# A change to a kernel

A Trainium2 kernel in raw Bass. Each change is traced through the code before it is run; then its result is given, and at the end why.

## The inputs

From the reference program:

~~~python
kernel_name = 'mk_gnn_preln_d2_gnn_r32_54ad1f'
~~~

The reference program's inputs, by name, type and shape:

~~~text
x: float32 [3125, 128]
src: int32 [100000]
dst: int32 [100000]
edge_attr_64: float32 [100000, 64]
edge_weight: float32 [100000]
edge_weight_n2: float32 [100000]
L0_gnn_cond: float32 [2]
L0_gnn_U_W: float32 [3, 128, 322]
L0_gnn_U_b: float32 [3, 128]
L0_gnn_Wih: float32 [3, 384, 128]
L0_gnn_Whh: float32 [3, 384, 128]
L0_gnn_bih: float32 [3, 384]
L0_gnn_bhh: float32 [3, 384]
L1_gnn_decay_lam: float32 [1]
~~~

## The kernel

This version passes the check below. Parts that the changes do not touch are left out, as marked.

~~~python
import concourse.bass as bass
from concourse import mybir
from contextlib import ExitStack
N, E, F, FE = 3125, 100000, 128, 64
ROUNDS = 3
P = 128
HI = -(-N // P)
NP = HI * P
WD = 7
KEYS = WD * HI
WPB = 8
BD = WPB * WD
BCOLS = HI * BD
NBLK = -(-N // BD)
ND = NBLK * BD
NWIN = NBLK * WPB
QUAD = 4
STEP = 2
TAKE = STEP * P
WT = 4
WPT = NWIN // WT
NCH = -(-E // P)
CT = -(-NCH // P)
NCP = CT * P
FULLCH = E // P
REC = 5
NODST = 4095
BIG = 1024.0
NBODY = NBLK // 2
WPTURN = 2 * WPB
QPB = WPTURN // QUAD
GE = 512
GJ = GE // P
SETS = 4
ERING = 7
GROUP_AT = (0, 1, 4, 7, 9, 11, 13)
FURTHER_AT = 2
NG = NBODY * ERING
GT = 2
GPT = NG // GT
FULLG = E // GE
GTAIL = E - FULLG * GE
EARLY = sum(u <= FURTHER_AT for u in GROUP_AT)
FIRST = 2 * BD
FIRST_FROM = FURTHER_AT + 1
SW = 32
EA = FE + 1
HB = 7
HALF = HB * BD
NHALF = NBLK // HB
NSUP = NHALF // 2
EPS = 1e-5
assert NG == FULLG + 1 and TAKE >= KEYS
def build(nc, x, src, dst, edge_attr, dt_in, norm_in, cond, U_W, U_b, Wih, Whh, bih, bhh, lam, out):
    f32, bf16, i32 = mybir.dt.float32, mybir.dt.bfloat16, mybir.dt.int32
    f16 = mybir.dt.float16
    ALU, ACT, AX = mybir.AluOpType, mybir.ActivationFunctionType, mybir.AxisListType
    ctx = ExitStack()
    with ctx:
        def sb(name, shape, dt=f32):
            return ctx.enter_context(nc.sbuf_tensor(name, shape, dt))
        def pb(name, shape):
            return ctx.enter_context(nc.psum_tensor(name, shape, f32))
        def sem(name):
            return ctx.enter_context(nc.semaphore(name))
        mat_dram = nc.dram_tensor("mat_dram", [NBLK, 2, P, BCOLS], f32, kind="Internal").ap()
        rec_dram = nc.dram_tensor("rec_dram", [NCP * P, REC], f32, kind="Internal").ap()
        dst_dram = nc.dram_tensor("dst_dram", [NCP, P], i32, kind="Internal").ap()
        ident = sb("ident", [P, P])
        ones = sb("ones", [P, P])
        x_nat = sb("x_nat", [P, HI, F])
        h_nat = sb("h_nat", [P, HI, F])
        hT = sb("hT", [P, NP])
# ... lines 74 to 78 left out
        TABW = WPTURN + NWIN
# ... lines 80 to 94 left out
        AREA = 2 * HB * BCOLS
        area = sb("area", [P, AREA])
        def carve(at, cols, dt=f32):
            v = area[:, at:at + cols]
            return v if dt == f32 else v.bitcast(dt)
        ROW = CT * P
        def take_rows(at, dt=f32, t=CT, e=P):
            return carve(at, t * e, dt).rearrange("p (t e) -> p t e", t=t)
# ... lines 103 to 110 left out
        NDIAG = 2 * CT + GT
# ... lines 112 to 137 left out
        def take(cols, dt=f32):
            nonlocal at
            v = carve(at, cols, dt)
            at += cols
            return v
        hot = [[take(STEP * P // 2, bf16).rearrange("p (j c) -> p j c", j=STEP) for _ in range(4)] for _ in range(SETS)]
        KP = KEYS + 1
# ... lines 145 to 164 left out
        agg = [sb(f"agg{c}", [P, HALF]) for c in range(2)]
        gate = sb("gate", [P, 4, HALF])
        wnat = ebuf[:, :, :, :].rearrange("p a b c -> p (a b c)")
        unat = wnat[:, 0:2 * F + FE + 2]
# ... lines 169 to 174 left out
        wts = sb("wts", [P, 9, F])
        bank = [pb(f"bank{i}", [P, 512]) for i in range(8)]
        psWin, psE, psX, psFirst = bank[0:4], bank[4:6], bank[6], bank[7]
        psXC, psXW = psX[:, 0:KEYS], psX[:, KEYS:2 * KEYS]
        psP, psM, psR, psZ, psI, psH, psT = bank[0:2], bank[2], bank[3], bank[4], bank[5], bank[6], bank[7]
        const_ready = sem("const_ready")
        pad_ready = sem("pad_ready")
# ... lines 182 to 235 left out
        deg_spread = sem("deg_spread")
        deg_out = sem("deg_out")
        strm_in = [sem(f"strm_in{c}") for c in range(2)]
        prod_done = sem("prod_done")
        prod_out = sem("prod_out")
        hdeg_ready = sem("hdeg_ready")
        msg_done = sem("msg_done")
        agg_ready = sem("agg_ready")
        gates_done = sem("gates_done")
        rz_ready = sem("rz_ready")
        cand_in = sem("cand_in")
        cand_ready = sem("cand_ready")
        gru_step = sem("gru_step")
        h_ready = sem("h_ready")
        w_in = sem("w_in")
        w_prep = sem("w_prep")
        w_turned = sem("w_turned")
        w_ready = sem("w_ready")
        t_done = sem("t_done")
        t_out = sem("t_out")
        res_ready = sem("res_ready")
        out_stored = sem("out_stored")
        AHEAD = 2
        NTB = -(-HI // 4)
        MOST = NCH * WPTURN + ERING * (N // SW)
        def batch(b):
            return 4 * b, min(4, HI - 4 * b)
        def wait(eng, s, v):
            if not (isinstance(v, int) and v <= 0):
                eng.wait_ge(s, v)
        def entry_regs(eng, name):
            return [eng.alloc_register(f"{name}_entry{n}") for n in range(QUAD)]
        def read4(eng, regs, row, most):
            eng.load(regs, row)
            return [eng.snap(g, min_val=0, max_val=most) for g in regs]
        block = ctx.enter_context(nc.Block())
        @block.sync
        def _(sp):
            sp.wait_ge(pad_ready, 2)
            whole = (CT - 1) * P * P
            k = FULLCH - (CT - 1) * P
            for rows, dram in ((rowDst, dst), (rowSrc, src), (rowDt, dt_in), (rowNorm, norm_in)):
                sp.dma_start(rows[:, 0:CT - 1, :],
                             dram[0:whole].rearrange("(t p e) -> p t e", p=P, e=P)).then_inc(rows_in, 16)
                sp.dma_start(rows[0:k, CT - 1, :],
                             dram[whole:whole + k * P].rearrange("(p e) -> p e", e=P)).then_inc(rows_in, 16)
                sp.dma_start(rows[k:k + 1, CT - 1, 0:E - FULLCH * P],
                             dram[FULLCH * P:E].rearrange("(p e) -> p e", p=1)).then_inc(rows_in, 16)
            k = FULLG - GPT
# ... lines 285 to 292 left out
            sp.wait_ge(xpad_ready, 1)
            sp.dma_start(x_nat[:, 0:HI - 1, :],
                         x[0:(HI - 1) * P, :].rearrange("(t p) f -> p t f", p=P)).then_inc(x_in, 16)
            sp.dma_start(x_nat[0:N - (HI - 1) * P, HI - 1, :], x[(HI - 1) * P:N, :]).then_inc(x_in, 16)
            sp.wait_ge(rows_in, 15 * 16)
            sp.dma_start(dst_dram.rearrange("(t p) e -> p t e", p=P), rowDst).then_inc(dst_stored, 16)
            def load_group(g, r, partitions=P):
                sp.dma_start(ebuf[0:partitions, r, :, 0:FE],
                             edge_attr[bass.ds(g * GE, partitions * GJ), :].rearrange("(p j) f -> p j f", j=GJ)
                             ).then_inc(e_in[r], 16)
# ... lines 303 to 309 left out
            def load_records(i, k):
                starts = read4(sp, regs, startTab[0:1, bass.ds(i * WPTURN + (WPTURN + k * QUAD), QUAD)], E + 2 * P)
                for v in range(QUAD):
                    sp.dma_start(recs[:, k * QUAD + v, :, :].rearrange("p j f -> p (j f)"),
                                 rec_dram[bass.ds(starts[v], TAKE), :].rearrange("(p j) f -> p (j f)", j=STEP)
                                 ).then_inc(rec_in[k], 16)
# ... lines 316 to 320 left out
            def further_records(i):
                any_further = sp.value_load(turnTab[0:1, bass.ds(i, 1)], min_val=0, max_val=MOST)
                with sp.If(any_further > 0):
                    span = read4(sp, regs, spanTab[0:1, bass.ds(i, 1), :], WPB)
                    for c in range(2):
                        with sp.If(span[2 * c + 1] > 0):
                            with sp.Fori(span[2 * c], span[2 * c + 1]) as v:
                                w = i * WPTURN + c * WPB + v
                                nx = sp.value_load(furtherTab[0:1, bass.ds(w, 1)], min_val=0, max_val=NCH)
                                with sp.If(nx > 0):
                                    xb = sp.value_load(beforeTab[0:1, bass.ds(w, 1)], min_val=0, max_val=NCH * NWIN)
                                    e0 = sp.value_load(startTab[0:1, bass.ds(w, 1)], min_val=0, max_val=E)
                                    with sp.Fori(0, nx) as n:
                                        sp.wait_ge(xhot_used, xb + n + AHEAD)
                                        at = nc.s_assert_within(e0 + n * P + TAKE, 0, NCP * P - P)
                                        sp.dma_start(xrec, rec_dram[bass.ds(at, P), :]).then_inc(xrec_in, 16)
            def store_turn(i, parity):
                sp.wait_ge(win_out, i * WPTURN + (WPTURN + SETS))
                sp.wait_ge(turn_ready, i + 2)
                b = i * 2 if isinstance(i, int) else nc.s_assert_within(i * 2, 0, NBLK - 2)
                sp.dma_start(mat_dram[bass.ds(b, 2), :, :, :].rearrange("o m p n -> p (o m) n"),
                             stage[parity].rearrange("p c m s d -> p (c m) (s d)")).then_inc(stored[parity], 16)
            def turn(i, parity, partitions, first=None):
                further_records(i)
                for k in range(QPB):
# ... lines 346 to 354 left out
                    load_records(i + 1, k)
                    for r in range(2 * k, min(2 * k + 2, ERING)):
                        sp.wait_ge(e_used, i * ERING + (max(r, EARLY) + 1))
                        load_group(i * ERING + ERING + r, r, partitions[r])
            with sp.Fori(0, NBODY // 2 - 1) as ii:
                turn(ii * 2, 0, [P] * ERING, first=ii)
                turn(ii * 2 + 1, 1, [P] * ERING)
# ... lines 362 to 367 left out
            sp.wait_ge(win_done, NWIN + SETS)
            sp.wait_ge(e_added, NG + AHEAD)
            sp.wait_ge(first_done, NBODY + 2)
            def load_weights(k):
                sp.dma_start(unat, U_W[k, :, :]).then_inc(w_in, 16)
                sp.dma_start(ihnat, Wih[k, :, :].rearrange("(g a) b -> a g b", a=P)).then_inc(w_in, 16)
                sp.dma_start(hhnat, Whh[k, :, :].rearrange("(g a) b -> a g b", a=P)).then_inc(w_in, 16)
                sp.dma_start(bnat[:, 0:1], U_b[k, :].rearrange("(a o) -> a o", o=1)).then_inc(w_in, 16)
                sp.dma_start(bnat[:, 1:4], bih[k, :].rearrange("(g a) -> a g", a=P), allow_slow_non_contiguous=True).then_inc(w_in, 16)
                sp.dma_start(bnat[:, 4:7], bhh[k, :].rearrange("(g a) -> a g", a=P), allow_slow_non_contiguous=True).then_inc(w_in, 16)
            def load_half(m, j, J, c):
                wait(sp, prod_done, J - 1)
                sp.dma_start(strm[c].rearrange("p b s d -> p b (s d)"),
                             mat_dram[bass.ds(j * HB, HB), m, :, :].rearrange("b p n -> p b n")
                             ).then_inc(strm_in[c], 16)
            load_weights(0)
            for k in range(1, ROUNDS + 1):
                m = 0 if k < ROUNDS else 1
                for c in range(2):
                    if k == 1 and c == 1:
                        sp.wait_ge(msg_done, NHALF)
                    load_half(m, c, k * NHALF + c, c)
                if k < ROUNDS:
                    sp.wait_ge(h_ready, k * NHALF + AHEAD)
                    load_weights(k)
                with sp.Fori(1, NSUP) as i:
                    for c in range(2):
                        load_half(m, i * 2 + c, i * 2 + (k * NHALF + c), c)
            for b in range(NTB):
                t0, n = batch(b)
                sp.wait_ge(res_ready, b + 1)
                if (t0 + n) * P <= N:
                    sp.dma_start(out[t0 * P:(t0 + n) * P, :].rearrange("(t p) f -> p t f", p=P),
                                 h_nat[:, t0:t0 + n, :]).then_inc(out_stored, 16)
                else:
                    sp.dma_start(out[t0 * P:N, :], h_nat[0:N - t0 * P, t0, :]).then_inc(out_stored, 16)
            sp.wait_ge(out_stored, 16 * NTB)
        @block.gpsimd
        def _(pool):
            def iota(out_ap, pattern, base=0, channel=0):
                return nc.gpsimd.iota(out_ap, pattern=pattern, base=base, channel_multiplier=channel,
                                      allow_small_or_imprecise_dtypes=True)
            nc.gpsimd.memset(x_nat[:, HI - 1, :], 0.0).then_inc(xpad_ready, 1)
            nc.gpsimd.memset(ident[:, :], 0.0).then_inc(const_ready, 1)
            nc.gpsimd.memset(ebuf[:, :, :, :], 1.0).then_inc(const_ready, 1)
            pool.wait_ge(const_ready, 1)
            nc.gpsimd.memset(ones[:, :], 1.0)
            nc.gpsimd.affine_select(out=ident[:, :], in_=ident[:, :], compare_op=ALU.not_equal, fill=1.0, base=0,
                                    pattern=[[-1, P]], channel_multiplier=1).then_inc(const_ready, 1)
            iota(iotaLo[:, :], [[1, P]])
            iota(iotaKey[:, :], [[1, KEYS]])
            iota(iotaS[:, :], [[1, SW]])
            iota(further[:, :], [[-SW, N // SW + 1]], base=-SW)
            iota(winLo[:, :], [[WPT * WD, WT]], channel=WD)
            iota(winHi[:, :], [[WPT * WD, WT]], base=WD - 1, channel=WD)
            iota(cLess[:, :], [[-1, NCP]], base=int(BIG))
            iota(cPlus[:, :], [[1, NCP]], base=1)
            nc.gpsimd.memset(zrow[:, :], 0.0).then_inc(const_ready, 1)
            iota(winBase[:, :], [[KEYS, TABW]], base=-KEYS * WPTURN)
            nc.gpsimd.memset(sumE[:, :], 0.0)
            nc.gpsimd.memset(eaw[:, :], 0.0).then_inc(const_ready, 1)
            pool.wait_ge(dst_stored, 16)
            pool.wait_ge(idx_ready, 1)
            for k in range(2):
                for q in range(WT):
                    nc.gpsimd.indirect_dma_start(
                        out=gath[0:WPT, k, q, :], out_offset=None, in_=dst_dram[:, :],
                        in_offset=bass.IndirectOffsetOnAxis(ap=rowIdx[0:WPT, k, q:q + 1], axis=0)).then_inc(gathered, 16)
            pool.wait_ge(tables_ready, 1)
            pool.wait_ge(rec_stored, 16)
            nc.gpsimd.memset(stage[1][:, :, 0, :, :], 0.0).then_inc(zeros_ready, 1)
            def per_row(w, j0, j1, f):
                return recs[:, w, j0:j1, f:f + 1].broadcast_to([P, j1 - j0, P])
            with pool.Fori(0, NBODY) as i:
                for u in range(WPTURN):
                    w, s = i * WPTURN + u, u % SETS
                    pool.wait_ge(hot0_ready, w + 1)
                    nc.gpsimd.tensor_tensor(hot[s][1][:, 0:1, :], hot[s][0][:, 0:1, :], per_row(u, 0, 1, 2), ALU.mult)
                    nc.gpsimd.tensor_tensor(hot[s][3], hot[s][0], per_row(u, 0, STEP, 4),
                                            ALU.mult).then_inc(hot3_ready, 1)
        @block.scalar
        def _(act):
            act.sem_inc(win_out, SETS)
            for parity in range(2):
                act.sem_inc(stored[parity], 16)
            act.sem_inc(rz_ready, AHEAD)
            act.wait_ge(lam_ready, 2)
            act.wait_ge(rows_in, 15 * 16)
# ... lines 456 to 465 left out
            def norm_apply(n):
                act.wait_ge(scale_ready, n)
                for t in range(HI):
                    nc.scalar.activation(h_nat[:, t, :], x_nat[:, t, :], ACT.Relu, bias=mscale[:, t:t + 1],
                                         scale=rstd[:, t:t + 1]).then_inc(norm_ready, 1)
            norm_apply(1)
            for b in range(NTB):
                t0, n = batch(b)
                act.wait_ge(t_done, b + 1)
                nc.scalar.copy(hT[:, t0 * P:(t0 + n) * P], bank[6 + b % 2][:, 0:n * P]).then_inc(t_out, 1)
            def window_out(i, parity, u):
                w, s, d = i * WPTURN + u, u % SETS, u % WPB * WD
                if u == 0:
                    act.wait_ge(stored[parity], i * 8 + (16 - parity * 8))
                    act.wait_ge(first_done, i + 1)
                act.wait_ge(win_done, w + (1 + SETS))
                nc.scalar.copy(stage[parity][:, u // WPB, :, :, d:d + WD],
                               psWin[s][:, 0:2 * KEYS].rearrange("p (m d s) -> p m s d", m=2, s=HI)).then_inc(win_out, 1)
            def first_sums_out(i):
                act.wait_ge(first_done, i + 1)
                nc.scalar.copy(firstAgg[:, bass.ds(i * FIRST, FIRST)], psFirst[:, 0:FIRST]).then_inc(first_out, 1)
# ... lines 487 to 505 left out
            act.wait_ge(tables_ready, 1)
            with act.Fori(0, NBODY // 2) as ii:
                turn(ii * 2, 0, first=ii)
                turn(ii * 2 + 1, 1)
            for before in (WPTURN - 2, WPTURN - 1):
                window_out(NBODY - 1, 1, before)
            for i in range(NBODY, NBODY + 2):
                first_sums_out(i)
            for j in range(NHALF):
                act.wait_ge(deg_spread, j + 1)
                nc.scalar.copy(degB[:, j * HALF:(j + 1) * HALF], bank[6 + j % 2][:, 0:HALF]).then_inc(deg_out, 1)
            def product_out(J, c):
                act.wait_ge(prod_done, J + 1)
                nc.scalar.copy(agg0[c][:, :], psP[c][:, 0:HALF]).then_inc(prod_out, 1)
            def message_out(J, c):
                act.wait_ge(msg_done, J + 1)
                nc.scalar.copy(agg[c][:, :], psM[:, 0:HALF]).then_inc(agg_ready, 1)
            def gates(J, c):
                act.wait_ge(gates_done, J + 1)
                act.wait_ge(h_ready, J + AHEAD)
                nc.scalar.activation(gate[:, 0, :], psR[:, 0:HALF], ACT.Sigmoid, bias=brz[:, 0:1])
                nc.scalar.activation(gate[:, 1, :], psZ[:, 0:HALF], ACT.Sigmoid, bias=brz[:, 1:2]).then_inc(rz_ready, 1)
                act.wait_ge(cand_in, J + 1 + AHEAD)
                nc.scalar.activation(gate[:, 2, :], gate[:, 3, :], ACT.Tanh, bias=bnat[:, 3:4]).then_inc(cand_ready, 1)
            for k in range(ROUNDS):
                for b in range(3):
                    act.wait_ge(w_turned, 3 * k + b + 1)
                    nc.scalar.copy(wts[:, 3 * b:3 * b + 3, :],
                                   bank[3 + b][:, 0:3 * F].rearrange("p (g c) -> p g c", g=3)).then_inc(w_ready, 1)
                J = k * NHALF
                if k == 0:
                    act.sem_inc(prod_out, NHALF)
                else:
                    product_out(J, 0)
                    product_out(J + 1, 1)
                message_out(J, 0)
                with act.Fori(1, NSUP) as i:
                    for c in range(2):
                        if k > 0:
                            product_out(i * 2 + (J + c), c)
                        message_out(i * 2 + (J + c - 1), 1 - c)
                        gates(i * 2 + (J + c - 2), c)
                J += NHALF
                message_out(J - 1, 1)
                gates(J - 2, 0)
                gates(J - 1, 1)
                if k < ROUNDS - 1:
                    for b in range(NTB):
                        t0, n = batch(b)
                        act.wait_ge(t_done, NTB * (k + 1) + b + 1)
                        nc.scalar.copy(h_nat[:, t0:t0 + n, :],
                                       bank[6 + b % 2][:, 0:n * P].rearrange("p (t f) -> p t f", f=F)).then_inc(t_out, 1)
            act.wait_ge(var_ready, 2)
            nc.scalar.activation(rstd[:, :], mv[:, :, 1], ACT.Sqrt).then_inc(std_ready, 1)
            norm_apply(2)
            with act.Fori(0, NSUP) as i:
                for c in range(2):
                    act.wait_ge(prod_done, i * 2 + (ROUNDS * NHALF + c + 1))
                    nc.scalar.copy(hT[:, bass.ds(i * (2 * HALF) + c * HALF, HALF)], psP[c][:, 0:HALF]).then_inc(prod_out, 1)
        @block.vector
        def _(dve):
            steps = [0]
            def link(ins):
                steps[0] += 1
                ins.then_inc(step_done, 1)
                dve.wait_ge(step_done, steps[0])
            dve.sem_inc(e_added, AHEAD)
            dve.sem_inc(ex_added, AHEAD)
            dve.sem_inc(h_ready, AHEAD)
            dve.sem_inc(cand_in, AHEAD)
            nc.vector.memset(rowDst, NODST)
            nc.vector.memset(rowSrc, 0)
            nc.vector.memset(rowG, NODST).then_inc(pad_ready, 1)
            nc.vector.memset(rowDt, 0.0)
            nc.vector.memset(rowNorm, 0.0).then_inc(pad_ready, 1)
            dve.wait_ge(small_in, 32)
# ... lines 582 to 584 left out
            dve.wait_ge(rows_in, 15 * 16)
            nc.vector.tensor_reduce(chMM[:, 0, :], rowDst, AX.X, ALU.min)
            nc.vector.tensor_reduce(chMM[:, 1, :], rowDst, AX.X, ALU.max)
            nc.vector.tensor_single_scalar(rowLoI, rowSrc, P - 1, ALU.bitwise_and).then_inc(int_ready, 1)
            dve.wait_ge(int_ready, 1)
            dve.wait_ge(const_ready, 3)
            def diagonal(n, value, size):
                nc.vector.tensor_scalar(diag[0:size, n, 0:size], ident[0:size, 0:size], value, None,
                                        ALU.mult).then_inc(diag_ready, 1)
            for k in range(2):
                for t in range(CT):
                    diagonal(k * CT + t, chMM[:, k, t:t + 1], P)
            for k, dest in enumerate((chMinB, chMaxB)):
                dve.wait_ge(diag_spread, CT * (k + 1))
                nc.vector.tensor_copy(dest[:, 0:512], bank[2 * k][:, :])
                nc.vector.tensor_copy(dest[:, 512:NCP], bank[2 * k + 1][:, 0:NCP - 512]).then_inc(spread_out, 1)
            dve.wait_ge(spread_out, 2)
            dve.wait_ge(const_ready, 4)
            W, C = slice(0, WPT), slice(0, NCH)
# ... lines 604 to 612 left out
            link(nc.vector.tensor_scalar(loHi[W, 0, :], loHi[W, 0, :], -1.0, BIG, ALU.mult, ALU.add))
            link(nc.vector.tensor_scalar(loHi[W, 0, :], loHi[W, 0, :], float(NCH), None, ALU.min))
            link(nc.vector.tensor_scalar(loHi[W, 1, :], loHi[W, 1, :], -1.0, 0.0, ALU.add, ALU.max))
            nc.vector.tensor_copy(rowIdx[W, :, :], loHi[W, :, :]).then_inc(idx_ready, 1)
# ... lines 617 to 619 left out
            for q in range(3):
# ... lines 621 to 624 left out
                if q < 2:
                    dve.wait_ge(part_ready, q + 1)
                    link(nc.vector.tensor_tensor(rowW, rowW, wbf[q], ALU.subtract))
            def tile_stats(t0, t1):
                for t in range(t0, t1):
                    last = nc.vector.bn_stats(stats[:, t, :], x_nat[:, t, :])
                return last
            def norm_stats():
                for t in range(HI):
                    last = nc.vector.bn_aggr(mv[:, t, :], stats[:, t, :])
                link(last)
                nc.vector.tensor_scalar(mv[:, :, 1], mv[:, :, 1], EPS, None, ALU.add).then_inc(var_ready, 1)
            def norm_scale(n):
                dve.wait_ge(std_ready, n)
                link(nc.vector.reciprocal(rstd[:, :], rstd[:, :]))
                nc.vector.scalar_tensor_tensor(mscale[:, :], mv[:, :, 0], -1.0, rstd[:, :], ALU.mult,
                                               ALU.mult).then_inc(scale_ready, 1)
            dve.wait_ge(x_in, 32)
            link(tile_stats(0, HI))
            norm_stats()
            nc.vector.tensor_reduce(gMM[0:GPT, 0, :], rowG[0:GPT], AX.X, ALU.min)
            nc.vector.tensor_reduce(gMM[0:GPT, 1, :], rowG[0:GPT], AX.X, ALU.max)
            link(nc.vector.tensor_copy(rowGf[0:GPT], rowG[0:GPT]))
            link(nc.vector.tensor_scalar(gMM[0:GPT], gMM[0:GPT], float(N - 1), None, ALU.min))
            for t in range(GT):
                diagonal(2 * CT + t, gMM[0:GPT, 0, t:t + 1], GPT)
# ... lines 651 to 680 left out
            R = [rowTab[:, n, :] for n in range(5)]
            G = [rowTab[:, n, 0:NG] for n in (4, 1, 2, 3)]
            link(nc.vector.memset(startTab[:, 0:WPTURN], 0))
            nc.vector.tensor_copy(startTab[:, WPTURN:TABW], bank[0][0:1, 0:NWIN]).then_inc(starts_ready, 1)
            nc.vector.tensor_copy(R[1], bank[1][0:1, 0:NWIN])
            nc.vector.tensor_copy(G[0], bank[2][0:1, 0:NG])
# ... lines 687 to 717 left out
            def rows_of(ap):
                return ap.rearrange("p (j o) -> p j o", o=1).broadcast_to([P, GJ, SW])
            along = iotaS[:, :].rearrange("p (o c) -> p o c", o=1).broadcast_to([P, GJ, SW])
            def quad_keys(i, k):
                dve.wait_ge(rec_in[k], i * (QUAD * 16) + QUAD * 16)
                sl = slice(k * QUAD, (k + 1) * QUAD)
                base = winBase[:, bass.ds(i * WPTURN + (WPTURN + k * QUAD), QUAD)]
                nc.vector.tensor_tensor(keyrel[:, sl, :], recs[:, sl, :, 1],
                                        base.rearrange("p (w o) -> p w o", o=1).broadcast_to([P, QUAD, STEP]),
                                        ALU.subtract).then_inc(keyrel_ready, 1)
                dve.wait_ge(keyrel_ready, i * QPB + (k + 1))
# ... lines 729 to 741 left out
            def further_edges(i, parity):
                span = read4(dve, span_regs, spanTab[0:1, bass.ds(i, 1), :], WPB)
                for c in range(2):
                    with dve.If(span[2 * c + 1] > 0):
                        with dve.Fori(span[2 * c], span[2 * c + 1]) as v:
                            w = i * WPTURN + c * WPB + v
                            nx = dve.value_load(furtherTab[0:1, bass.ds(w, 1)], min_val=0, max_val=NCH)
                            with dve.If(nx > 0):
                                xb = dve.value_load(beforeTab[0:1, bass.ds(w, 1)], min_val=0, max_val=NCH * NWIN)
                                with dve.Fori(0, nx) as n:
# ... lines 752 to 759 left out
                                    nc.vector.tensor_scalar(xkey[:, 0:KEYS], iotaKey[:, :], xkeyrel, None,
                                                            ALU.is_equal).then_inc(xhot_ready, 1)
                                    dve.wait_ge(xhot_used, xb + n + 1 + AHEAD)
                                    dve.wait_ge(win_out, i * WPTURN + SETS)
                                    for m, ps in enumerate((psXC, psXW)):
# ... lines 765 to 769 left out
            def group_rel(g):
                return dstG[:, bass.ds(g, 1), :].rearrange("p o j -> p (o j)")
            def further_groups(i):
                for r in range(ERING):
                    g = i * ERING + r
                    nx = dve.value_load(grpFurther[0:1, bass.ds(g, 1)], min_val=0, max_val=N // SW)
                    with dve.If(nx > 0):
                        xb = dve.value_load(grpBefore[0:1, bass.ds(g, 1)], min_val=0, max_val=NG * (N // SW))
                        d0 = dve.value_load(grpFirst[0:1, bass.ds(i, 1), r:r + 1], min_val=0, max_val=N - 1)
                        with dve.Fori(0, nx) as n:
# ... lines 780 to 784 left out
                            dve.wait_ge(ex_done, xb + n + 1)
                            dve.wait_ge(e_added, i * ERING + (1 + AHEAD))
                            dve.wait_ge(ex_added, xb + n + AHEAD)
                            cols = bass.ds(nc.s_assert_within(d0 + n * SW + SW, 0, N - 1), SW)
                            nc.vector.tensor_tensor(sumE[:, cols], sumE[:, cols], psXC[0:EA, 0:SW],
                                                    ALU.add).then_inc(ex_added, 1)
                            dve.wait_ge(ex_added, xb + n + 1 + AHEAD)
            def further_work(i, parity):
                any_further = dve.value_load(turnTab[0:1, bass.ds(i, 1)], min_val=0, max_val=MOST)
                with dve.If(any_further > 0):
                    further_edges(i, 1 - parity)
                    if not isinstance(i, int):
                        groups_further = dve.value_load(groupTab[0:1, bass.ds(i, 1)], min_val=0, max_val=MOST)
                        with dve.If(groups_further > 0):
                            further_groups(i)
                dve.sem_inc(turn_ready, 1)
            def group_hot(i, r):
                nc.vector.tensor_tensor(ehot[r], along, rows_of(group_rel(i * ERING + r)),
                                        ALU.is_equal).then_inc(ehot_ready, 1)
            def group_add(i, r, d0):
                g = i * ERING + r
                dve.wait_ge(e_used, g + 1)
                dve.wait_ge(e_added, g + AHEAD)
                nc.vector.tensor_tensor(sumE[:, bass.ds(d0, SW)], sumE[:, bass.ds(d0, SW)],
                                        psE[r % 2][0:EA, r // 2 * SW:(r // 2 + 1) * SW], ALU.add).then_inc(e_added, 1)
# ... lines 810 to 813 left out
            def turn(i, parity):
                for u in range(WPTURN):
# ... lines 816 to 827 left out
                    if u == FURTHER_AT:
                        further_work(i, parity)
            with dve.Fori(0, NBODY // 2) as ii:
                turn(ii * 2, 0)
                turn(ii * 2 + 1, 1)
            further_work(NBODY, 0)
            def weights(k):
                dve.wait_ge(w_in, 16 * 6 * (k + 1))
                nc.vector.tensor_copy(eaw[:, 0:FE], unat[:, 2 * F:2 * F + FE])
                nc.vector.tensor_tensor(brz[:, 0:2], bnat[:, 1:3], bnat[:, 4:6], ALU.add)
                link(nc.vector.scalar_tensor_tensor(cbv[:, 0:1], condB[:, 0:1], unat[:, 2 * F + FE:2 * F + FE + 1],
                                                    bnat[:, 0:1], ALU.mult, ALU.add))
                nc.vector.scalar_tensor_tensor(eaw[:, FE:FE + 1], condB[:, 1:2], unat[:, 2 * F + FE + 1:2 * F + FE + 2],
                                               cbv[:, 0:1], ALU.mult, ALU.add).then_inc(w_prep, 1)
            def times_degree(j, J, c):
                wait(dve, msg_done, J - 1)
                cols = bass.ds(j * HALF, HALF)
                nc.vector.tensor_tensor(hdeg[c][:, :], hT[:, cols], degB[:, cols], ALU.mult).then_inc(hdeg_ready, 1)
            def update(j, J):
                cols = bass.ds(j * HALF, HALF)
                dve.wait_ge(rz_ready, J + 1 + AHEAD)
                nc.vector.scalar_tensor_tensor(gate[:, 3, :], psH[:, 0:HALF], bnat[:, 6:7], gate[:, 0, :],
                                               ALU.add, ALU.mult).then_inc(gru_step, 1)
                dve.wait_ge(gru_step, J * 3 + 1)
                nc.vector.tensor_tensor(gate[:, 3, :], gate[:, 3, :], psI[:, 0:HALF], ALU.add).then_inc(cand_in, 1)
                dve.wait_ge(cand_ready, J + 1)
                nc.vector.tensor_tensor(gate[:, 3, :], hT[:, cols], gate[:, 2, :], ALU.subtract).then_inc(gru_step, 1)
                dve.wait_ge(gru_step, J * 3 + 2)
                nc.vector.tensor_tensor(gate[:, 3, :], gate[:, 3, :], gate[:, 1, :], ALU.mult).then_inc(gru_step, 1)
                dve.wait_ge(gru_step, J * 3 + 3)
                nc.vector.tensor_tensor(hT[:, cols], gate[:, 2, :], gate[:, 3, :], ALU.add).then_inc(h_ready, 1)
            dve.wait_ge(deg_out, NHALF)
            for k in range(ROUNDS):
                weights(k)
                J = k * NHALF
                dve.wait_ge(h_ready, J + AHEAD)
                times_degree(0, J, 0)
                times_degree(1, J + 1, 1)
                with dve.Fori(1, NSUP) as i:
                    for c in range(2):
                        times_degree(i * 2 + c, i * 2 + (J + c), c)
                        update(i * 2 + (c - 2), i * 2 + (J + c - 2))
                J += NHALF
                update(NHALF - 2, J - 2)
                update(NHALF - 1, J - 1)
            for b in range(NTB):
                t0, n = batch(b)
                dve.wait_ge(t_done, NTB * (ROUNDS + 0) + b + 1)
                nc.vector.tensor_tensor(x_nat[:, t0:t0 + n, :], x_nat[:, t0:t0 + n, :],
                                        bank[6 + b % 2][:, 0:n * P].rearrange("p (t f) -> p t f", f=F),
                                        ALU.add).then_inc(t_out, 1)
                if b > 0:
                    dve.wait_ge(t_out, NTB * ROUNDS + b)
                    tile_stats(4 * (b - 1), 4 * b)
            dve.wait_ge(t_out, NTB * (ROUNDS + 1))
            link(tile_stats(4 * (NTB - 1), HI))
            norm_stats()
            norm_scale(2)
            for b in range(NTB):
                t0, n = batch(b)
                dve.wait_ge(t_done, NTB * (ROUNDS + 1) + b + 1)
                nc.vector.tensor_tensor(h_nat[:, t0:t0 + n, :], x_nat[:, t0:t0 + n, :],
                                        bank[6 + b % 2][:, 0:n * P].rearrange("p (t f) -> p t f", f=F),
                                        ALU.add).then_inc(res_ready, 1)
        @block.tensor
        def _(pe):
            pe.sem_inc(win_done, SETS)
            pe.sem_inc(xhot_used, AHEAD)
            pe.wait_ge(const_ready, 3)
            for k in range(2):
                for t in range(CT):
                    n = k * CT + t
                    pe.wait_ge(diag_ready, n + 1)
                    nc.tensor.matmul(bank[2 * k + t // 4][:, t % 4 * P:(t % 4 + 1) * P], ones[:, :],
                                     diag[:, n, :], start=True, stop=True).then_inc(diag_spread, 1)
            for t in range(GT):
                pe.wait_ge(diag_ready, 2 * CT + t + 1)
                nc.tensor.matmul(bank[4][:, t * GPT:(t + 1) * GPT], ones[0:GPT, :],
                                 diag[0:GPT, 2 * CT + t, 0:GPT], start=True, stop=True).then_inc(diag_spread, 1)
            for j in range(GJ):
                for t in range(GT):
                    last = nc.tensor.transpose(bank[5 + j // 2][:, (j % 2) * NG + t * GPT:(j % 2) * NG + (t + 1) * GPT],
                                               rowGf[0:GPT, t, bass.ds(j, P, GJ)], ident[0:GPT, 0:GPT])
            last.then_inc(grp_turned, 1)
            pe.wait_ge(lohi_ready, 1)
            for k in range(2):
                for q in range(WT):
                    nc.tensor.matmul(bank[k][0:1, q * WPT:(q + 1) * WPT], colTab[0:WPT, k, q:q + 1],
                                     ident[0:WPT, 0:WPT], start=True, stop=True)
                for t in range(GT):
                    last = nc.tensor.matmul(bank[2][0:1, k * NG + t * GPT:k * NG + (t + 1) * GPT],
                                            gMM[0:GPT, k, t:t + 1], ident[0:GPT, 0:GPT], start=True, stop=True)
            last.then_inc(lohi_turned, 1)
            def turn_tiles(source, n0):
                for b in range(NTB):
                    t0, n = batch(b)
                    if b >= 2:
                        pe.wait_ge(res_ready if n0 > NTB * ROUNDS else t_out,
                                   b - 1 if n0 > NTB * ROUNDS else n0 + b - 1)
                    for t in range(n):
                        last = nc.tensor.transpose(bank[6 + b % 2][:, t * P:(t + 1) * P], source(t0 + t), ident[:, :])
                    last.then_inc(t_done, 1)
            pe.wait_ge(norm_ready, HI)
            turn_tiles(lambda t: h_nat[:, t, :], 0)
            pe.wait_ge(tables_ready, 1)
            pe.wait_ge(t_out, NTB)
            regs = entry_regs(pe, "pe")
            def further_edges(i):
                span = read4(pe, regs, spanTab[0:1, bass.ds(i, 1), :], WPB)
                for c in range(2):
                    with pe.If(span[2 * c + 1] > 0):
                        with pe.Fori(span[2 * c], span[2 * c + 1]) as v:
                            w = i * WPTURN + c * WPB + v
                            nx = pe.value_load(furtherTab[0:1, bass.ds(w, 1)], min_val=0, max_val=NCH)
                            with pe.If(nx > 0):
                                xb = pe.value_load(beforeTab[0:1, bass.ds(w, 1)], min_val=0, max_val=NCH * NWIN)
                                with pe.Fori(0, nx) as n:
                                    pe.wait_ge(xhot_ready, xb + n + 1)
                                    nc.tensor.matmul(psXC[:, 0:KEYS], xhot[0], xkey[:, 0:KEYS], start=True, stop=True)
                                    for q in range(3):
                                        last = nc.tensor.matmul(psXW[:, 0:KEYS], xhot[q + 1], xkey[:, 0:KEYS],
                                                                start=q == 0, stop=q == 2)
                                    last.then_inc(xhot_used, 1)
            def window(i, u):
# ... lines 952 to 954 left out
                for j in range(STEP):
                    nc.tensor.matmul(psWin[s][:, 0:KEYS], hot[s][0][:, j, :], key[s][:, j, 0:KEYS],
                                     start=j == 0, stop=j == STEP - 1)
                pe.wait_ge(hot2_ready, w + 1)
                pe.wait_ge(hot3_ready, w + 1)
                for j in range(STEP):
                    for q in range(3):
                        last = nc.tensor.matmul(psWin[s][:, KEYS:2 * KEYS], hot[s][q + 1][:, j, :], key[s][:, j, 0:KEYS],
                                                start=j == 0 and q == 0, stop=j == STEP - 1 and q == 2)
                last.then_inc(win_done, 1)
            def further_groups(i):
                for r in range(ERING):
                    g = i * ERING + r
                    nx = pe.value_load(grpFurther[0:1, bass.ds(g, 1)], min_val=0, max_val=N // SW)
                    with pe.If(nx > 0):
                        xb = pe.value_load(grpBefore[0:1, bass.ds(g, 1)], min_val=0, max_val=NG * (N // SW))
                        with pe.Fori(0, nx) as n:
                            pe.wait_ge(e_in[r], i * 16 + 16)
                            pe.wait_ge(exhot_ready, xb + n + 1)
                            for j in range(GJ):
                                last = nc.tensor.matmul(psXC[0:EA, 0:SW], ebuf[:, r, j, :], exhot[:, j, :],
                                                        start=j == 0, stop=j == GJ - 1)
                            last.then_inc(ex_done, 1)
            def further_work(i):
                any_further = pe.value_load(turnTab[0:1, bass.ds(i, 1)], min_val=0, max_val=MOST)
                with pe.If(any_further > 0):
                    further_edges(i)
                    if not isinstance(i, int):
                        groups_further = pe.value_load(groupTab[0:1, bass.ds(i, 1)], min_val=0, max_val=MOST)
                        with pe.If(groups_further > 0):
                            further_groups(i)
            def group(i, r):
                g = i * ERING + r
                pe.wait_ge(e_in[r], i * 16 + 16)
                pe.wait_ge(ehot_ready, g + 1)
                pe.wait_ge(e_added, g - 1 + AHEAD)
                for j in range(GJ):
                    last = nc.tensor.matmul(psE[r % 2][0:EA, r // 2 * SW:(r // 2 + 1) * SW], ebuf[:, r, j, :],
                                            ehot[r][:, j, :], start=j == 0, stop=j == GJ - 1)
                last.then_inc(e_used, 1)
            def first_product(parity, u):
                left = WPTURN - FIRST_FROM
                for s in range((u - FIRST_FROM) * HI // left, (u + 1 - FIRST_FROM) * HI // left):
                    last = nc.tensor.matmul(psFirst[:, 0:FIRST], h_nat[:, s, :], stage[parity][:, :, 0, s, :],
                                            start=s == 0, stop=s == HI - 1)
                if u == WPTURN - 1:
                    last.then_inc(first_done, 1)
            def first_product_may_start(i):
                pe.wait_ge(turn_ready, i + 1)
                pe.wait_ge(win_out, i * WPTURN + SETS)
                pe.wait_ge(first_out, i + 1)
            pe.wait_ge(zeros_ready, 1)
            nc.tensor.matmul(psFirst[:, 0:FIRST], h_nat[:, 0, :], stage[1][:, :, 0, 0, :],
                             start=True, stop=True).then_inc(first_done, 1)
            with pe.Fori(0, NBODY // 2) as ii:
                for parity in range(2):
                    i = ii * 2 + parity
# ... lines 1012 to 1022 left out
            for u in range(FIRST_FROM, WPTURN):
                first_product(1, u)
            pe.wait_ge(e_added, NG + AHEAD)
            pe.wait_ge(first_out, NBODY + 2)
            for j in range(NHALF):
                if j >= 2:
                    pe.wait_ge(deg_out, j - 1)
                nc.tensor.matmul(bank[6 + j % 2][:, 0:HALF], ones[FE:FE + 1, :],
                                 sumE[FE:FE + 1, j * HALF:(j + 1) * HALF], start=True, stop=True).then_inc(deg_spread, 1)
            pe.wait_ge(deg_out, NHALF)
            def product(J, c, h_rows=None):
                pe.wait_ge(strm_in[c], 8 * (J - c - NHALF) + 16)
                wait(pe, prod_out, J - 1)
                for s in range(HI):
                    if h_rows is not None:
                        h_rows(s)
                    last = nc.tensor.matmul(psP[c][:, 0:HALF], h_nat[:, s, :], strm[c][:, :, s, :],
                                            start=s == 0, stop=s == HI - 1)
                last.then_inc(prod_done, 1)
            def message(j, J, c, first=False):
                sums = firstAgg[:, bass.ds(2 * FIRST + j * HALF, HALF)] if first else agg0[c][:, :]
                pe.wait_ge(prod_out, J + 1)
                pe.wait_ge(hdeg_ready, J + 1)
                wait(pe, agg_ready, J)
                nc.tensor.matmul(psM[:, 0:HALF], wts[:, 1, :], sums, start=True, stop=False)
                nc.tensor.matmul(psM[:, 0:HALF], wts[:, 0, :], hdeg[c][:, :], start=False, stop=False)
                nc.tensor.matmul(psM[:, 0:HALF], wts[0:EA, 2, :], sumE[0:EA, bass.ds(j * HALF, HALF)],
                                 start=False, stop=True).then_inc(msg_done, 1)
            def gru(j, J, c):
                pe.wait_ge(agg_ready, J + 1)
                cols = bass.ds(j * HALF, HALF)
                pe.wait_ge(rz_ready, J + AHEAD)
                for g, ps in ((0, psR), (1, psZ)):
                    nc.tensor.matmul(ps[:, 0:HALF], wts[:, 3 + g, :], agg[c][:, :], start=True, stop=False)
                    nc.tensor.matmul(ps[:, 0:HALF], wts[:, 6 + g, :], hT[:, cols], start=False, stop=True)
                pe.wait_ge(cand_in, J + AHEAD)
                nc.tensor.matmul(psI[:, 0:HALF], wts[:, 5, :], agg[c][:, :], start=True, stop=True)
                nc.tensor.matmul(psH[:, 0:HALF], wts[:, 8, :], hT[:, cols], start=True, stop=True).then_inc(gates_done, 1)
            for k in range(ROUNDS):
                pe.wait_ge(w_prep, k + 1)
                pe.wait_ge(h_ready, k * NHALF + AHEAD)
                raw = [unat[:, 0:F], unat[:, F:2 * F], eaw[:, :]] + [ihnat[:, g, :] for g in range(3)] + \
                      [hhnat[:, g, :] for g in range(3)]
                for n, m in enumerate(raw):
                    last = nc.tensor.transpose(bank[3 + n // 3][:, n % 3 * F:(n % 3 + 1) * F], m, ident[:, :])
                    if n % 3 == 2:
                        last.then_inc(w_turned, 1)
                J = k * NHALF
                if k == 0:
                    pe.sem_inc(prod_done, NHALF)
                else:
                    product(J, 0, lambda s: pe.wait_ge(t_out, NTB * k + s // 4 + 1))
                    product(J + 1, 1)
                pe.wait_ge(w_ready, 3 * (k + 1))
                message(0, J, 0, k == 0)
                with pe.Fori(1, NSUP) as i:
                    for c in range(2):
                        if k > 0:
                            product(i * 2 + (J + c), c)
                        message(i * 2 + (c - 1), i * 2 + (J + c - 1), 1 - c, k == 0)
                        gru(i * 2 + (c - 2), i * 2 + (J + c - 2), c)
                J += NHALF
                message(NHALF - 1, J - 1, 1, k == 0)
                gru(NHALF - 2, J - 2, 0)
                gru(NHALF - 1, J - 1, 1)
                pe.wait_ge(h_ready, J + AHEAD)
                turn_tiles(lambda t: hT[:, t * P:(t + 1) * P], NTB * (k + 1))
            J = ROUNDS * NHALF
            product(J, 0, lambda s: pe.wait_ge(norm_ready, HI + s + 1))
            product(J + 1, 1)
            with pe.Fori(1, NSUP) as i:
                for c in range(2):
                    product(i * 2 + (J + c), c)
            pe.wait_ge(prod_out, J + NHALF)
            turn_tiles(lambda t: hT[:, t * P:(t + 1) * P], NTB * (ROUNDS + 1))
    return nc
_ORDER = ["x", "src", "dst", "edge_attr_64", "edge_weight", "edge_weight_n2", "L0_gnn_cond", "L0_gnn_U_W", "L0_gnn_U_b",
          "L0_gnn_Wih", "L0_gnn_Whh", "L0_gnn_bih", "L0_gnn_bhh", "L1_gnn_decay_lam"]
def kernel(**inputs):
    import numpy as np
    import concourse.bacc as bacc
    from concourse.bass_utils import run_bass_kernel_spmd
    nc = bacc.Bacc("TRN2", target_bir_lowering=False, num_devices=1)
    arrays, args = {}, []
    for name in _ORDER:
        a = np.ascontiguousarray(inputs[name])
        arrays[f"in_{name}"] = a
        args.append(nc.dram_tensor(f"in_{name}", a.shape, mybir.dt.from_np(a.dtype), kind="ExternalInput").ap())
    out = nc.dram_tensor("out", (N, F), mybir.dt.float32, kind="ExternalOutput").ap()
    build(nc, *args, out)
    r = run_bass_kernel_spmd(nc, [arrays], core_ids=[0])
    return r.results[0]["out"]
~~~

## The check

Each version is built for the chip and then run in the instruction-level simulator with its race detector on. The run must end, and the outputs must be finite and agree with the reference within bounds. A version can fail by a data race, a semaphore race, a deadlock, NaN or inf, wrong values, a read of memory that it has not written, or a refusal by the build. The simulator fills memory that was never written with NaN and refuses most reads of bytes that still belong to an earlier tile.

## Change 1, to the kernel above

~~~diff
--- before.py
+++ after.py
@@ -257,6 +257,7 @@
         out_stored = sem("out_stored")
         AHEAD = 2
         NTB = -(-HI // 4)
+        TURN_BANK = (0, 1, 2, 7, 2, 7, 2)
         MOST = NCH * WPTURN + ERING * (N // SW)
         def batch(b):
             return 4 * b, min(4, HI - 4 * b)
@@ -554,7 +555,8 @@
                         t0, n = batch(b)
                         act.wait_ge(t_done, NTB * (k + 1) + b + 1)
                         nc.scalar.copy(h_nat[:, t0:t0 + n, :],
-                                       bank[6 + b % 2][:, 0:n * P].rearrange("p (t f) -> p t f", f=F)).then_inc(t_out, 1)
+                                       bank[TURN_BANK[b]][:, 0:n * P].rearrange("p (t f) -> p t f", f=F)
+                                       ).then_inc(t_out, 1)
             act.wait_ge(var_ready, 2)
             nc.scalar.activation(rstd[:, :], mv[:, :, 1], ACT.Sqrt).then_inc(std_ready, 1)
             norm_apply(2)
@@ -874,7 +876,7 @@
                 t0, n = batch(b)
                 dve.wait_ge(t_done, NTB * (ROUNDS + 0) + b + 1)
                 nc.vector.tensor_tensor(x_nat[:, t0:t0 + n, :], x_nat[:, t0:t0 + n, :],
-                                        bank[6 + b % 2][:, 0:n * P].rearrange("p (t f) -> p t f", f=F),
+                                        bank[TURN_BANK[b]][:, 0:n * P].rearrange("p (t f) -> p t f", f=F),
                                         ALU.add).then_inc(t_out, 1)
                 if b > 0:
                     dve.wait_ge(t_out, NTB * ROUNDS + b)
@@ -918,8 +920,8 @@
                     last = nc.tensor.matmul(bank[2][0:1, k * NG + t * GPT:k * NG + (t + 1) * GPT],
                                             gMM[0:GPT, k, t:t + 1], ident[0:GPT, 0:GPT], start=True, stop=True)
             last.then_inc(lohi_turned, 1)
-            def turn_tiles(source, n0):
-                for b in range(NTB):
+            def turn_tiles(source, n0, b0=0, b1=NTB):
+                for b in range(b0, b1):
                     t0, n = batch(b)
                     if b >= 2:
                         pe.wait_ge(res_ready if n0 > NTB * ROUNDS else t_out,
@@ -1058,6 +1060,17 @@
                 pe.wait_ge(cand_in, J + AHEAD)
                 nc.tensor.matmul(psI[:, 0:HALF], wts[:, 5, :], agg[c][:, :], start=True, stop=True)
                 nc.tensor.matmul(psH[:, 0:HALF], wts[:, 8, :], hT[:, cols], start=True, stop=True).then_inc(gates_done, 1)
+            def turn_h(k):
+                for b in range(NTB):
+                    t0, n = batch(b)
+                    halves = min(-(-(t0 + n) * P // HALF), NHALF)
+                    pe.wait_ge(h_ready, k * NHALF + halves + AHEAD)
+                    if b >= 4:
+                        pe.wait_ge(t_out, NTB * (k + 1) + b - 1)
+                    for t in range(n):
+                        last = nc.tensor.transpose(bank[TURN_BANK[b]][:, t * P:(t + 1) * P],
+                                                   hT[:, (t0 + t) * P:(t0 + t + 1) * P], ident[:, :])
+                    last.then_inc(t_done, 1)
             for k in range(ROUNDS):
                 pe.wait_ge(w_prep, k + 1)
                 pe.wait_ge(h_ready, k * NHALF + AHEAD)
@@ -1085,16 +1098,20 @@
                 message(NHALF - 1, J - 1, 1, k == 0)
                 gru(NHALF - 2, J - 2, 0)
                 gru(NHALF - 1, J - 1, 1)
-                pe.wait_ge(h_ready, J + AHEAD)
-                turn_tiles(lambda t: hT[:, t * P:(t + 1) * P], NTB * (k + 1))
+                turn_h(k)
             J = ROUNDS * NHALF
             product(J, 0, lambda s: pe.wait_ge(norm_ready, HI + s + 1))
             product(J + 1, 1)
-            with pe.Fori(1, NSUP) as i:
+            with pe.Fori(1, NSUP - 1) as i:
                 for c in range(2):
                     product(i * 2 + (J + c), c)
+            product(J + NHALF - 2, 0)
+            pe.wait_ge(prod_out, J + NHALF - 2)
+            early = (NHALF - 2) * HALF // (4 * P)
+            turn_tiles(lambda t: hT[:, t * P:(t + 1) * P], NTB * (ROUNDS + 1), 0, early)
+            product(J + NHALF - 1, 1)
             pe.wait_ge(prod_out, J + NHALF)
-            turn_tiles(lambda t: hT[:, t * P:(t + 1) * P], NTB * (ROUNDS + 1))
+            turn_tiles(lambda t: hT[:, t * P:(t + 1) * P], NTB * (ROUNDS + 1), early, NTB)
     return nc
 _ORDER = ["x", "src", "dst", "edge_attr_64", "edge_weight", "edge_weight_n2", "L0_gnn_cond", "L0_gnn_U_W", "L0_gnn_U_b",
           "L0_gnn_Wih", "L0_gnn_Whh", "L0_gnn_bih", "L0_gnn_bhh", "L1_gnn_decay_lam"]
~~~

### Trace

1. The hunks, in order.
 - `TURN_BANK = (0, 1, 2, 7, 2, 7, 2)`: a Python tuple of seven bank numbers, one per batch (NTB = 7).
 - ACT copy into `h_nat` (k < 2): reads `bank[TURN_BANK[b]]` in place of bank 6 or 7.
 - DVE residual add into `x_nat` (k = 2): the same bank change.
 - `turn_tiles` gains `b0, b1`; waits and banks 6/7 are unchanged inside it.
 - New `turn_h(k)` on PE: waits on `h_ready` per batch and on `t_out` from b = 4; transposes `hT` into TURN_BANK; increments `t_done`.
 - The round end calls `turn_h(k)`; the full `h_ready` wait before the turn goes away.
 - Tail: the product loop is shortened to i = 1, 2. Product J+6 is written out, then a wait on `prod_out`, batches 0 to early-1, product J+7, a wait, and the remaining batches.

2. Constants. HI = 25, HALF = 7*56 = 392, NHALF = 8, NSUP = 4, NTB = 7. Batch b has tiles 4b to 4b+3; batch 6 has tile 24 alone. Columns of `hT` used by updates: 8*392 = 3136 of 3200.

3. Does `turn_h` read `hT` before its update? `halves` is ceil of 512/392 = 2, 1024 → 3, 1536 → 4, 2048 → 6, 2560 → 7, 3072 → 8, 3200 → 9 cut to 8. `h_ready` starts at 2 (`dve.sem_inc(h_ready, AHEAD)`) and each `update` adds 1, so `k * NHALF + halves + AHEAD` means exactly halves 0 to halves-1 of this round are written. Batch 3 ends at column 2048, inside half 5 (1960 to 2351), and waits for 6. Columns past 3136 come from the initial ACT copies, ordered by `pe.wait_ge(t_out, NTB)`. Later updates write disjoint columns. Covered.

4. Are banks 0, 1, 2 and 7 free at `turn_h`? Banks 0/1 (`psP`): `message(NHALF - 1, J - 1, ...)` waited `prod_out` >= J, so ACT has read every product of the round. For k = 0 those banks were `psWin`; PE has since waited on `first_out` NBODY+2 and on `agg_ready`, ACT increments that come after the window copies, and the Trainium skill's PSUM page gives ScalarE a strict FIFO. Bank 2 (`psM`): `gru(NHALF - 1, J - 1, 1)` waited `agg_ready` >= J. Bank 7: in round 0 the last reader was the degree copy, behind `pe.wait_ge(deg_out, NHALF)`; later, the previous round's batch 5, behind the `h_rows` wait, which at s = 24 needs `t_out` >= NTB*k + 7. Banks 3 to 6, where gates and updates may still be reading, are not touched. No collision here.

5. Reuse within `turn_h`. b = 4 (bank 2, after b = 2) needs `t_out` base+3, three batches out. b = 5 (bank 7, after b = 3) needs base+4. b = 6 (bank 2, after b = 4) needs base+5. All exact.

6. Next round's writers. `product(J, 0, ...)` into bank 0 waits before its s = 0 matmul for `t_out` base+1, so the batch 0 copy out of bank 0 is finished; by s = 24 all seven are out, so bank 1 and bank 2 are free for `product(J + 1, 1)` and `message`. Weight transposes into banks 3 to 5 still wait for the full `h_ready`. After k = 2, the product waits on `norm_ready` above HI, which follows DVE's last `t_out` through `scale_ready`. Good.

7. Could `turn_h` hang? For k < 2, ACT reaches its copies after `gates(J - 1, 1)`, whose PE inputs are issued before `turn_h`. For k = 2, DVE reaches its adds after `update(NHALF - 1, J - 1)`, likewise independent of it. `t_done` counts are 7(k+1)+b+1 on both sides. It moves on.

8. Tail counts, J = 24. The loop now gives products 26 to 29. Product 30 waits `strm_in[0]` >= 8*(30-0-8)+16 = 192, twelve loads of 16, and `prod_out` >= 29. Product 31 waits `strm_in[1]` >= 8*22+16 = 192 and `prod_out` >= 30. These agree with SP's loads.

9. Early columns. `pe.wait_ge(prod_out, 30)`: k = 0 contributes 8 by `sem_inc`, rounds 1 and 2 give 16, so 30 means halves 0 to 5 of the final product are in `hT`, columns 0 to 2351. `early` = 6*392 // 512 = 4; batches 0 to 3 read columns 0 to 2047. ACT meanwhile writes columns 2352 up for half 6. `hT` is sound.

10. What does DVE do when an early batch is turned? Its last loop waits `t_done` >= `NTB * (ROUNDS + 1) + b + 1` = 29+b and then executes `nc.vector.tensor_tensor(h_nat[:, t0:t0 + n, :], x_nat[:, t0:t0 + n, :], ...)` with `.then_inc(res_ready, 1)`. The destination is `h_nat`. Is anyone still reading `h_nat`? Each `product` issues `nc.tensor.matmul(psP[c][:, 0:HALF], h_nat[:, s, :], strm[c][:, :, s, :], ...)` for s = 0 to 24. Product 31 now stands after batches 0 to 3 on PE, so it reads all 25 tiles of `h_nat` after DVE has been allowed to overwrite tiles 0 to 15. Before the change every product preceded the first of these `t_done` increments, which protected `h_nat`.

11. Following the order batch by batch. `turn_tiles` has n0 = 28 > 21, so b = 2 waits `res_ready` >= 1 and b = 3 waits `res_ready` >= 2. Hence DVE's overwrites of tiles 0 to 7 are certainly complete before product 31: those matmuls take final output rows instead of the normalised features. DVE's overwrites of tiles 8 to 11 (`t_done` >= 31) and 12 to 15 (`t_done` >= 32) have no wait from PE before product 31. Its waits are `strm_in[1]` >= 192, which SP raises after `prod_done` >= 30 and the load, and `prod_out` >= 30, already met. Neither depends on `res_ready` 3 or 4. In the other direction, DVE waits only for `t_done` 31 and 32, raised before product 31. So DVE's write and PE's read of `h_nat[:, 8:16, :]` have no order between them.

12. Remaining places. After product 31, `prod_out` >= 32 precedes batches 4 to 6; b = 4 waits `res_ready` >= 3 before reusing bank 6. The PSUM use of banks 6/7 stays apart from `psP` banks 0/1. Product 30 is safe, since it precedes every final `t_done` on the in-order PE. No cycle: DVE's adds need only `t_done` and the residual.

13. Weighing. Two consequences come from one fault, the reuse of `h_nat` as the output buffer while the last product is still to read it. Tiles 0 to 7 are overwritten in an ordered way and would spoil output nodes from column 2744 on (half 7) as finite wrong values, seen only when outputs are compared at the end. Tiles 8 to 15 are an unordered DVE write against a PE read, which the race detector meets during the run. The forecast is a data race on `h_nat`, with wrong values behind it if the detector were to stay silent.

Verdict before the run: it fails with a data race (chance of passing: 3 in 100).

### Result

The version failed with a data race.

~~~text
RaceCondition: Single-core race (core 0)
READ(h_nat) without proper synchronization with prior op WRITE(h_nat) which is DVE instruction #3178, but this READ is only synchronized with DVE instructions through #3177.
Prior Instruction I-5945 : DVE TensorTensor wait:S[t_done]>=31 out=[dt.float32@h_nat_set+1024:[[3200, 128], [1, 512]]] in=[dt.float32@x_nat_set+1024:[[3200, 128], [1, 512]], dt.float32@bank6_set:[[512, 128], [1, 512]]] op=AluOpType.add  update:S[res_ready]++1
Current Instruction I-8777 :  PE Matmult out=[dt.float32@bank1_set:[[512, 128], [1, 392]]] in=[dt.float32@area_set+10248:[[19600, 128], [1400, 7], [1, 56]], dt.float32@h_nat_set+1024:[[3200, 128], [1, 128]]] start_tensor_calc=False stop_tensor_calc=False tile_size=(128, 128) tile_position=(0, 0) 
~~~

## Trying a fix

Steps 10 and 11 found it. `h_nat_set+1024` is tile 8 (8 * 128), so I-5945 is batch 2's residual add under `t_done` >= 31. I-8777 is product 31's s = 8 matmul into `bank1`, synchronized only through DVE #3177, not #3178.

~~~diff
--- before.py
+++ after.py
@@ -400,7 +400,7 @@
                 if (t0 + n) * P <= N:
                     sp.dma_start(out[t0 * P:(t0 + n) * P, :].rearrange("(t p) f -> p t f", p=P),
-                                 h_nat[:, t0:t0 + n, :]).then_inc(out_stored, 16)
+                                 x_nat[:, t0:t0 + n, :]).then_inc(out_stored, 16)
                 else:
-                    sp.dma_start(out[t0 * P:N, :], h_nat[0:N - t0 * P, t0, :]).then_inc(out_stored, 16)
+                    sp.dma_start(out[t0 * P:N, :], x_nat[0:N - t0 * P, t0, :]).then_inc(out_stored, 16)
             sp.wait_ge(out_stored, 16 * NTB)
         @block.gpsimd
@@ -889,5 +889,5 @@
                 t0, n = batch(b)
                 dve.wait_ge(t_done, NTB * (ROUNDS + 1) + b + 1)
-                nc.vector.tensor_tensor(h_nat[:, t0:t0 + n, :], x_nat[:, t0:t0 + n, :],
+                nc.vector.tensor_tensor(x_nat[:, t0:t0 + n, :], x_nat[:, t0:t0 + n, :],
                                         bank[6 + b % 2][:, 0:n * P].rearrange("p (t f) -> p t f", f=F),
                                         ALU.add).then_inc(res_ready, 1)
~~~

The final sums now land in `x_nat`, so `h_nat` stays whole for product 31 and the early turns remain. ACT's last reads of `x_nat` precede `norm_ready` 50, which product 24 awaited before any final `t_done`. Both store forms read `x_nat` after `res_ready`; no count or allocation changes. The remaining risk is a fault in the tail past product 31, which the stopped run never reached, but its waits recount correctly. Chance of passing: 94 in 100.

The patched version passed the check.

The run confirms that the tail, with batches 0 to 3 turned before product 31, passes once the last sums go to `x_nat`; the patched version was not run on a chip. The patch cures the fault and adds no wait. The early turns, `turn_h` and the new banks all stay. It gives up only the residual in `x_nat`, which nothing printed reads afterwards. The three edits were tested together, so none is proven alone.

## Why change 1 failed

The rule comes from the code and the message: a write must be ordered after the last read that still needs the old value of the bytes it overwrites. Before the change, PE issued all the products ahead of the first final `t_done`, and waited for `prod_out` >= 32 as well. That order kept `h_nat` safe from DVE's last loop.

A chip would be harmed too (not run). The waits force tiles 0 to 7 to be overwritten before product 31, and the Trainium skill's architecture overview calls unsynchronised access between engines a real hazard.

The trace in hindsight. Step 10 decided it by asking who still reads `h_nat` once DVE may write. Step 11 split the ordered tiles 0 to 7 from the unordered tiles 8 to 15, and the race was reported at the first tile past that boundary. The recounts of steps 8 and 9 hold: 192 for both stream waits, `prod_out` 30 and `early` = 4.

The wrong values named for tiles 0 to 7 follow from the code but were not seen in a run. The patched version lacks both consequences, since its last loop leaves `h_nat` unwritten. It keeps `turn_h` and the new bank order, so its pass agrees with steps 3 to 9 as far as the simulator goes. Step 4 leans on left-out `turn` lines for the earlier window copies, though the printed window copies and ACT's order support it.

To carry over. When part of a stage is issued ahead of an earlier stage's last step, follow the early completion signal to its consumer and check whether that consumer writes a buffer the remaining step still reads.
